# Per-tile arrival semaphores, a cap on loads in flight, and a new spread of the row gathers in the pipelined embedding and interaction kernel

A Trainium2 kernel in raw Bass, reviewed for correctness before it was run.

## The reference

~~~python
import numpy as np
import jax
import jax.numpy as jnp
def _softmax(x, axis=-1):
    return jax.nn.softmax(x, axis=axis)
def _gelu(x):
    return jax.nn.gelu(x, approximate=True)
def _silu(x):
    return jax.nn.silu(x)
def _sigmoid(x):
    return jax.nn.sigmoid(x)
def _layernorm(x, axis=-1, eps=1e-05):
    m = jnp.mean(x, axis=axis, keepdims=True)
    v = jnp.var(x, axis=axis, keepdims=True)
    return (x - m) / jnp.sqrt(v + eps)
def _scatter_add(tgt, idx, src, axis=0):
    return tgt.at[idx].add(src)
def _segment_sum(src, seg, n):
    return jax.ops.segment_sum(src, seg, n)
kernel_name = 'mk_dlrm_tower_d1_rec_r8_1f33e9'
def setup_inputs(seed: int=0):
    np.random.seed(seed)
    _w = jnp.asarray
    def _rec_inputs():
        import jax
        import jax.numpy as jnp
        _tk = jax.random.key(seed)
        dense_ctx = jax.random.normal(jax.random.fold_in(_tk, 190), (512, 16), jnp.float32)
        ids = jnp.stack([jax.random.randint(jax.random.fold_in(_tk, 200 + f), (512,), 0, v, jnp.int32) for f, v in enumerate([1250, 1250, 1250, 125000, 1000, 125000, 1000, 1000, 1250, 1000, 1000, 125000, 12500, 125000, 1000, 1000, 12500, 1250, 1250, 1250, 1000, 12500, 12500, 1250, 125000, 12500, 125000, 1250, 1250, 12500, 1250, 1250])], axis=1)
        tbl_0 = 0.05 * jax.random.normal(jax.random.fold_in(_tk, 500 + 0), (1250, 16), jnp.float32)
        tbl_1 = 0.05 * jax.random.normal(jax.random.fold_in(_tk, 500 + 1), (1250, 16), jnp.float32)
        tbl_2 = 0.05 * jax.random.normal(jax.random.fold_in(_tk, 500 + 2), (1250, 16), jnp.float32)
        tbl_3 = 0.05 * jax.random.normal(jax.random.fold_in(_tk, 500 + 3), (125000, 16), jnp.float32)
        tbl_4 = 0.05 * jax.random.normal(jax.random.fold_in(_tk, 500 + 4), (1000, 16), jnp.float32)
        tbl_5 = 0.05 * jax.random.normal(jax.random.fold_in(_tk, 500 + 5), (125000, 16), jnp.float32)
        tbl_6 = 0.05 * jax.random.normal(jax.random.fold_in(_tk, 500 + 6), (1000, 16), jnp.float32)
        tbl_7 = 0.05 * jax.random.normal(jax.random.fold_in(_tk, 500 + 7), (1000, 16), jnp.float32)
        tbl_8 = 0.05 * jax.random.normal(jax.random.fold_in(_tk, 500 + 8), (1250, 16), jnp.float32)
        tbl_9 = 0.05 * jax.random.normal(jax.random.fold_in(_tk, 500 + 9), (1000, 16), jnp.float32)
        tbl_10 = 0.05 * jax.random.normal(jax.random.fold_in(_tk, 500 + 10), (1000, 16), jnp.float32)
        tbl_11 = 0.05 * jax.random.normal(jax.random.fold_in(_tk, 500 + 11), (125000, 16), jnp.float32)
        tbl_12 = 0.05 * jax.random.normal(jax.random.fold_in(_tk, 500 + 12), (12500, 16), jnp.float32)
        tbl_13 = 0.05 * jax.random.normal(jax.random.fold_in(_tk, 500 + 13), (125000, 16), jnp.float32)
        tbl_14 = 0.05 * jax.random.normal(jax.random.fold_in(_tk, 500 + 14), (1000, 16), jnp.float32)
        tbl_15 = 0.05 * jax.random.normal(jax.random.fold_in(_tk, 500 + 15), (1000, 16), jnp.float32)
        tbl_16 = 0.05 * jax.random.normal(jax.random.fold_in(_tk, 500 + 16), (12500, 16), jnp.float32)
        tbl_17 = 0.05 * jax.random.normal(jax.random.fold_in(_tk, 500 + 17), (1250, 16), jnp.float32)
        tbl_18 = 0.05 * jax.random.normal(jax.random.fold_in(_tk, 500 + 18), (1250, 16), jnp.float32)
        tbl_19 = 0.05 * jax.random.normal(jax.random.fold_in(_tk, 500 + 19), (1250, 16), jnp.float32)
        tbl_20 = 0.05 * jax.random.normal(jax.random.fold_in(_tk, 500 + 20), (1000, 16), jnp.float32)
        tbl_21 = 0.05 * jax.random.normal(jax.random.fold_in(_tk, 500 + 21), (12500, 16), jnp.float32)
        tbl_22 = 0.05 * jax.random.normal(jax.random.fold_in(_tk, 500 + 22), (12500, 16), jnp.float32)
        tbl_23 = 0.05 * jax.random.normal(jax.random.fold_in(_tk, 500 + 23), (1250, 16), jnp.float32)
        tbl_24 = 0.05 * jax.random.normal(jax.random.fold_in(_tk, 500 + 24), (125000, 16), jnp.float32)
        tbl_25 = 0.05 * jax.random.normal(jax.random.fold_in(_tk, 500 + 25), (12500, 16), jnp.float32)
        tbl_26 = 0.05 * jax.random.normal(jax.random.fold_in(_tk, 500 + 26), (125000, 16), jnp.float32)
        tbl_27 = 0.05 * jax.random.normal(jax.random.fold_in(_tk, 500 + 27), (1250, 16), jnp.float32)
        tbl_28 = 0.05 * jax.random.normal(jax.random.fold_in(_tk, 500 + 28), (1250, 16), jnp.float32)
        tbl_29 = 0.05 * jax.random.normal(jax.random.fold_in(_tk, 500 + 29), (12500, 16), jnp.float32)
        tbl_30 = 0.05 * jax.random.normal(jax.random.fold_in(_tk, 500 + 30), (1250, 16), jnp.float32)
        tbl_31 = 0.05 * jax.random.normal(jax.random.fold_in(_tk, 500 + 31), (1250, 16), jnp.float32)
        _rk = jax.random.fold_in(_tk, 7)
        W_top1 = 0.0693375 * jax.random.normal(jax.random.fold_in(_tk, 801), (208, 512), jnp.float32)
        W_top2 = 0.0441942 * jax.random.normal(jax.random.fold_in(_tk, 802), (512, 256), jnp.float32)
        W_top3 = 0.0625 * jax.random.normal(jax.random.fold_in(_tk, 803), (256, 1), jnp.float32)
        b_top1 = jnp.zeros((512,), jnp.float32)
        b_top2 = jnp.zeros((256,), jnp.float32)
        return (dense_ctx, ids, tbl_0, tbl_1, tbl_2, tbl_3, tbl_4, tbl_5, tbl_6, tbl_7, tbl_8, tbl_9, tbl_10, tbl_11, tbl_12, tbl_13, tbl_14, tbl_15, tbl_16, tbl_17, tbl_18, tbl_19, tbl_20, tbl_21, tbl_22, tbl_23, tbl_24, tbl_25, tbl_26, tbl_27, tbl_28, tbl_29, tbl_30, tbl_31, W_top1, b_top1, W_top2, b_top2, W_top3)
    dense_ctx, ids, tbl_0, tbl_1, tbl_2, tbl_3, tbl_4, tbl_5, tbl_6, tbl_7, tbl_8, tbl_9, tbl_10, tbl_11, tbl_12, tbl_13, tbl_14, tbl_15, tbl_16, tbl_17, tbl_18, tbl_19, tbl_20, tbl_21, tbl_22, tbl_23, tbl_24, tbl_25, tbl_26, tbl_27, tbl_28, tbl_29, tbl_30, tbl_31, W_top1, b_top1, W_top2, b_top2, W_top3 = _rec_inputs()
    def _L0_rec_setup():
        import jax, jax.numpy as jnp
        import numpy as np
        B, M, D = (2048, 32, 16)
        LAYERS = [64, 64, 64]
        key = jax.random.key(seed)
        ks = jax.random.split(key, 4)
        inp = {'embeddings': jax.random.normal(ks[0], (B, M, D), dtype=jnp.float32)}
        hk_1 = M
        for i, hk in enumerate(LAYERS):
            scale = (2.0 / (M * hk_1 + hk)) ** 0.5
            inp[f'W{i}'] = jax.random.normal(ks[i + 1], (M, hk_1, hk), dtype=jnp.float32) * scale
            hk_1 = hk
        return inp
    _L0_rec_all = _L0_rec_setup()
    _L0_rec_in = {k: v for k, v in _L0_rec_all.items() if k in ('W0', 'W1', 'W2')}
    del _L0_rec_all
    return {'dense_ctx': dense_ctx, 'ids': ids, 'tbl_0': tbl_0, 'tbl_1': tbl_1, 'tbl_2': tbl_2, 'tbl_3': tbl_3, 'tbl_4': tbl_4, 'tbl_5': tbl_5, 'tbl_6': tbl_6, 'tbl_7': tbl_7, 'tbl_8': tbl_8, 'tbl_9': tbl_9, 'tbl_10': tbl_10, 'tbl_11': tbl_11, 'tbl_12': tbl_12, 'tbl_13': tbl_13, 'tbl_14': tbl_14, 'tbl_15': tbl_15, 'tbl_16': tbl_16, 'tbl_17': tbl_17, 'tbl_18': tbl_18, 'tbl_19': tbl_19, 'tbl_20': tbl_20, 'tbl_21': tbl_21, 'tbl_22': tbl_22, 'tbl_23': tbl_23, 'tbl_24': tbl_24, 'tbl_25': tbl_25, 'tbl_26': tbl_26, 'tbl_27': tbl_27, 'tbl_28': tbl_28, 'tbl_29': tbl_29, 'tbl_30': tbl_30, 'tbl_31': tbl_31, 'W_top1': W_top1, 'b_top1': b_top1, 'W_top2': W_top2, 'b_top2': b_top2, 'W_top3': W_top3, 'L0_rec_W0': _L0_rec_in['W0'], 'L0_rec_W1': _L0_rec_in['W1'], 'L0_rec_W2': _L0_rec_in['W2']}
def reference(dense_ctx, ids, tbl_0, tbl_1, tbl_2, tbl_3, tbl_4, tbl_5, tbl_6, tbl_7, tbl_8, tbl_9, tbl_10, tbl_11, tbl_12, tbl_13, tbl_14, tbl_15, tbl_16, tbl_17, tbl_18, tbl_19, tbl_20, tbl_21, tbl_22, tbl_23, tbl_24, tbl_25, tbl_26, tbl_27, tbl_28, tbl_29, tbl_30, tbl_31, W_top1, b_top1, W_top2, b_top2, W_top3, L0_rec_W0, L0_rec_W1, L0_rec_W2):
    import jax
    import jax.numpy as jnp
    def _L0_rec_ref(embeddings, W0, W1, W2):
        import jax, jax.numpy as jnp
        import numpy as np
        B, M, D = (2048, 32, 16)
        LAYERS = [64, 64, 64]
        x0 = embeddings
        xk = x0
        outs = []
        for W in (W0, W1, W2):
            xk = jax.nn.relu(jnp.einsum('bmd,bhd,mhk->bkd', x0, xk, W))
            outs.append(jnp.sum(xk, axis=2))
        return jnp.concatenate(outs, axis=1)
    e = jnp.stack([tbl_0[ids[:, 0]], tbl_1[ids[:, 1]], tbl_2[ids[:, 2]], tbl_3[ids[:, 3]], tbl_4[ids[:, 4]], tbl_5[ids[:, 5]], tbl_6[ids[:, 6]], tbl_7[ids[:, 7]], tbl_8[ids[:, 8]], tbl_9[ids[:, 9]], tbl_10[ids[:, 10]], tbl_11[ids[:, 11]], tbl_12[ids[:, 12]], tbl_13[ids[:, 13]], tbl_14[ids[:, 14]], tbl_15[ids[:, 15]], tbl_16[ids[:, 16]], tbl_17[ids[:, 17]], tbl_18[ids[:, 18]], tbl_19[ids[:, 19]], tbl_20[ids[:, 20]], tbl_21[ids[:, 21]], tbl_22[ids[:, 22]], tbl_23[ids[:, 23]], tbl_24[ids[:, 24]], tbl_25[ids[:, 25]], tbl_26[ids[:, 26]], tbl_27[ids[:, 27]], tbl_28[ids[:, 28]], tbl_29[ids[:, 29]], tbl_30[ids[:, 30]], tbl_31[ids[:, 31]]], axis=1)
    z = _L0_rec_ref(e, L0_rec_W0, L0_rec_W1, L0_rec_W2)
    z = z.reshape(z.shape[0], -1)
    h = jnp.concatenate([z, dense_ctx], axis=1)
    h = jnp.maximum(h @ W_top1 + b_top1, 0.0)
    h = jnp.maximum(h @ W_top2 + b_top2, 0.0)
    y = h @ W_top3
    return y
_drawn_inputs = setup_inputs
def setup_inputs(seed=0):
    import zlib
    import numpy as np
    out = dict(_drawn_inputs(seed))
    spreads = {'b_top1': (0.0, 2.0), 'b_top2': (0.0, 0.8)}
    factors = {'tbl_0': 8.0,
     'tbl_1': 8.0,
     'tbl_2': 8.0,
     'tbl_3': 8.0,
     'tbl_4': 8.0,
     'tbl_5': 8.0,
     'tbl_6': 8.0,
     'tbl_7': 8.0,
     'tbl_8': 8.0,
     'tbl_9': 8.0,
     'tbl_10': 8.0,
     'tbl_11': 8.0,
     'tbl_12': 8.0,
     'tbl_13': 8.0,
     'tbl_14': 8.0,
     'tbl_15': 8.0,
     'tbl_16': 8.0,
     'tbl_17': 8.0,
     'tbl_18': 8.0,
     'tbl_19': 8.0,
     'tbl_20': 8.0,
     'tbl_21': 8.0,
     'tbl_22': 8.0,
     'tbl_23': 8.0,
     'tbl_24': 8.0,
     'tbl_25': 8.0,
     'tbl_26': 8.0,
     'tbl_27': 8.0,
     'tbl_28': 8.0,
     'tbl_29': 8.0,
     'tbl_30': 8.0,
     'tbl_31': 8.0,
     'L0_rec_W0': 3.779,
     'L0_rec_W1': 8.0,
     'L0_rec_W2': 8.0,
     'dense_ctx': 8.0}
    for name, (base, spread) in spreads.items():
        noise = np.random.default_rng([zlib.crc32(name.encode()), seed]).standard_normal(out[name].shape)
        drawn = base * np.exp(spread * noise) if base else spread * noise
        out[name] = jnp.asarray(drawn.astype(out[name].dtype))
    for name, factor in factors.items():
        out[name] = (out[name] * factor).astype(out[name].dtype)
    return out
~~~

## The kernel before

This version passed the check below.

~~~python
from contextlib import ExitStack
import concourse.bass as bass
from concourse import mybir
F32 = mybir.dt.float32
I32 = mybir.dt.int32
ALU = mybir.AluOpType
ACT = mybir.ActivationFunctionType
AX_X = mybir.AxisListType.X
P = 128
BATCH, FIELDS, DIM, HID = 512, 32, 16, 64
CHUNK = 32
N = CHUNK * DIM
PAIR = 2 * N
STREAMS = 2
GROUPS = BATCH // (2 * CHUNK * STREAMS)
PAIRS = GROUPS * STREAMS
MREP = 4
HROWS = P // MREP
TILES = FIELDS // MREP
HHALF = HID // HROWS
L0TILES = 5
QUART = 4
GATHERS = 2 * CHUNK // QUART
F_TOP1, F_TOP2 = 512, 256
PROLOGUE = [(0, 0), (1, 0), (0, 1), (1, 1), (2, 0)]
BODY = [(0, 0), (2, 1), (0, 1), (1, 0), (1, 1), (2, 0)]
END = [(2, 1)]
ALL_STEPS = len(PROLOGUE) + (GROUPS - 1) * len(BODY) + len(END)
ZRING = 3
PRING = 4
POOL_T = 2
PROLOGUE_GATHERS = {1: (0, 0, 8), 2: (0, 8, 16), 3: (1, 0, 8), 4: (1, 8, 16)}
BODY_GATHERS = {1: (0, 0, 8), 3: (0, 8, 16), 4: (1, 0, 8), 5: (1, 8, 16)}
def vector_units(layer):
    if layer == 0:
        return [(0, 0, 2), (0, 2, 2), (0, 4, 1)]
    return [(g, t, 2) for g in range(HHALF) for t in range(0, TILES - POOL_T, 2)]
def pool_units(layer):
    return [] if layer == 0 else [(g, t) for g in range(HHALF) for t in range(TILES - POOL_T, TILES)]
def tensor_order(layer):
    v, p = len(vector_units(layer)), len(pool_units(layer))
    if not p:
        return [("v", n) for n in range(v)]
    order, done = [], 0
    for n in range(v):
        while done < p and done * v < n * p:
            order.append(("p", done))
            done += 1
        if n == v - 1:
            order += [("p", m) for m in range(done, p)]
        order.append(("v", n))
    return order
SIZE = {
    "steps": lambda layer: 1,
    "vector": lambda layer: len(vector_units(layer)),
    "pool": lambda layer: len(pool_units(layer)),
    "relayed": lambda layer: 1 if layer == 0 else HHALF,
}
def total(what, steps):
    return sum(SIZE[what](layer) for layer, _ in steps)
class Section:
    def __init__(self, steps, g):
        self.steps, self.g = steps, g
    def before(self, what, k):
        if self.steps is PROLOGUE:
            return total(what, self.steps[:k])
        return total(what, PROLOGUE) + (self.g - 1) * total(what, BODY) + total(what, self.steps[:k])
    def slot(self, what, k, ring):
        assert total(what, BODY) % ring == 0
        ahead = [] if self.steps is PROLOGUE else PROLOGUE
        return (total(what, ahead) + total(what, self.steps[:k])) % ring
    def group(self, k):
        if self.steps is PROLOGUE:
            return 0
        return self.g - 1 if self.steps[k] == (2, 1) else self.g
    def relay_count(self, k):
        return 2 * self.group(k) + self.steps[k][0]
def table_rows(shapes):
    first, at = [], 0
    for rows in shapes:
        first.append(at)
        at += rows
    return first, at
def cin_dlrm(nc, table, ids, first_row, w0a, w0b, w1, w2, wt1, bt1, wt2, bt2, wt3, dense, out):
    with ExitStack() as ctx:
        def sb(name, shape, dt=F32):
            return ctx.enter_context(nc.sbuf_tensor(name, shape, dt))
        def ps(name, shape):
            return ctx.enter_context(nc.psum_tensor(name, shape, F32))
        def sem(name):
            return ctx.enter_context(nc.semaphore(name))
        fields_dram = [nc.dram_tensor(f"fields{s}", (2 * FIELDS, PAIR), F32).ap() for s in range(STREAMS)]
        ids_sb = sb("ids_sb", [P, PAIRS * GATHERS], I32)
        first_sb = sb("first_sb", [P, GATHERS], I32)
        index = [sb(f"index{s}", [P, GATHERS], I32) for s in range(STREAMS)]
        gathered = [sb(f"gathered{s}", [P, GATHERS, DIM]) for s in range(STREAMS)]
        own = [sb(f"own{s}", [P, PAIR]) for s in range(STREAMS)]
        rotated = [sb(f"rotated{s}", [P, L0TILES, PAIR]) for s in range(STREAMS)]
        fields = [sb(f"fields_sb{s}", [P, TILES, PAIR]) for s in range(STREAMS)]
        hidden = [sb(f"hidden{s}", [P, HHALF, PAIR]) for s in range(STREAMS)]
        relu_out = [sb(f"relu_out{n}", [P, N]) for n in range(2)]
        vz = sb("vz", [P, ZRING, 2, PAIR])
        pz = sb("pz", [P, PRING, PAIR])
        w0a_sb = sb("w0a_sb", [P, L0TILES * HID])
        w0b_sb = sb("w0b_sb", [P, L0TILES * HID])
        w_sb = [sb("w0_sb", [P, L0TILES, HID]),
                sb("w1_sb", [P, HHALF * TILES, HID]), sb("w2_sb", [P, HHALF * TILES, HID])]
        feats = [sb(f"feats{layer}", [P, PAIRS, CHUNK]) for layer in range(3)]
        stack01 = sb("stack01", [P, BATCH])
        stack2 = sb("stack2", [P, BATCH])
        wt1_sb = sb("wt1_sb", [P, F_TOP1])
        wt1d_sb = sb("wt1d_sb", [P, F_TOP1])
        wt2_sb = sb("wt2_sb", [P, F_TOP1 // P, F_TOP2])
        wt3_sb = sb("wt3_sb", [P, F_TOP2 // P])
        bt1_sb = sb("bt1_sb", [P, F_TOP1 // P])
        bt2_sb = sb("bt2_sb", [P, F_TOP2 // P])
        top1 = vz[:, 0, :, :].rearrange("p a (m n) -> p (a m) n", n=BATCH)
        top2 = vz[:, 1, 0, :].rearrange("p (m n) -> p m n", n=BATCH)
        y_sb = vz[0:1, 2, 0, 0:BATCH]
        factor = [ps(f"factor{n}", [P, PAIR]) for n in range(2)]
        acc = ps("acc", [P, 2, N])
        spare = ps("spare", [P, 2, N])
        ids_in = sem("ids_in")
        index_ready = sem("index_ready")
        rows_in = [sem(f"rows_in{s}") for s in range(STREAMS)]
        scratch_in = [sem(f"scratch_in{s}") for s in range(STREAMS)]
        own_in = [sem(f"own_in{s}") for s in range(STREAMS)]
        rotated_in = [[sem(f"rotated_in{s}_{u}") for u in range(len(vector_units(0)))] for s in range(STREAMS)]
        fields_in = [sem(f"fields_in{s}") for s in range(STREAMS)]
        w0_in, w0_ready, w1_in, w2_in = sem("w0_in"), sem("w0_ready"), sem("w1_in"), sem("w2_in")
        top_in, stack01_in, stack2_in = sem("top_in"), sem("stack01_in"), sem("stack2_in")
        factor_ready = sem("factor_ready")
        vz_ready, vz_used = sem("vz_ready"), sem("vz_used")
        pz_ready, pz_used = sem("pz_ready"), sem("pz_used")
        relu_done, sums_done = sem("relu_done"), sem("sums_done")
        relayed = [sem(f"relayed{s}") for s in range(STREAMS)]
        top1_ps, top1_done = sem("top1_ps"), sem("top1_done")
        top2_ps, top2_done = sem("top2_ps"), sem("top2_done")
        y_ps, y_done, out_done = sem("y_ps"), sem("y_done"), sem("out_done")
        def top1_bank(m):
            return factor[m // 2][:, (m % 2) * N:(m % 2 + 1) * N]
        block = ctx.enter_context(nc.Block())
        @block.sync
        def _(sp):
            sp.dma_start(ids_sb[:, :], ids).then_inc(ids_in, 16)
            sp.dma_start(first_sb[:, :], first_row).then_inc(ids_in, 16)
            sp.dma_start(w0a_sb[:, :], w0a).then_inc(w0_in, 16)
            sp.dma_start(w0b_sb[:, :], w0b).then_inc(w0_in, 16)
            sp.dma_start(w_sb[1][:, :, :], w1).then_inc(w1_in, 16)
            sp.dma_start(w_sb[2][:, :, :], w2).then_inc(w2_in, 16)
            def held(value, name):
                register = sp.alloc_register(f"sp_{name}")
                sp.reg_mov(register, value)
                return sp.snap(register)
            def counts(s, g, section):
                values = {"rows": 16 * GATHERS * (g + 1), "scratch": 32 * (g + 1)}
                if section is not None:
                    values["read"] = 16 * TILES * g
                    last = Section(PROLOGUE, 0) if section is PROLOGUE else Section(BODY, g - 1)
                    values["rotated_used"] = last.before("vector", last.steps.index((0, s)) + 1)
                    layer2 = last if s == 0 else Section(BODY, g)
                    k = layer2.steps.index((2, s)) + 1
                    values["fields_used"] = layer2.before("vector", k)
                    values["fields_used_pool"] = layer2.before("pool", k)
                return {name: v if isinstance(v, int) else held(v, f"{name}{s}") for name, v in values.items()}
            def spread(s, value):
                sp.wait_ge(rows_in[s], value["rows"])
                if "read" in value:
                    sp.wait_ge(fields_in[s], value["read"])
                for half in (fields_dram[s][0:FIELDS, :], fields_dram[s][FIELDS:2 * FIELDS, :]):
                    sp.dma_start(half.rearrange("m (q x) -> (m q) x", q=QUART),
                                 gathered[s][:, :, :].rearrange("p b d -> p (b d)")).then_inc(scratch_in[s], 16)
                sp.wait_ge(scratch_in[s], value["scratch"])
                if "rotated_used" in value:
                    sp.wait_ge(vz_ready, value["rotated_used"])
                span = fields_dram[s]
                sp.dma_start(own[s][:, :],
                             span[0:FIELDS, None, :].broadcast_to([FIELDS, MREP, PAIR])).then_inc(own_in[s], 16)
                for t in range(L0TILES):
                    turn = bass.AP(span.tensor, span.offset + MREP * t * PAIR,
                                   [[PAIR, FIELDS], [PAIR, MREP], [1, PAIR]])
                    sp.dma_start(rotated[s][:, t, :], turn).then_inc(rotated_in[s][t // 2], 16)
            def spread_fields(s, value):
                span = fields_dram[s]
                if "fields_used" in value:
                    sp.wait_ge(vz_ready, value["fields_used"])
                    sp.wait_ge(pz_ready, value["fields_used_pool"])
                for t in range(TILES):
                    each = bass.AP(span.tensor, span.offset + MREP * t * PAIR,
                                   [[0, HROWS], [PAIR, MREP], [1, PAIR]])
                    sp.dma_start(fields[s][:, t, :], each).then_inc(fields_in[s], 16)
            for s in range(STREAMS):
                spread(s, counts(s, 0, None))
                spread_fields(s, counts(s, 0, None))
            sp.dma_start(wt1_sb[:, :], wt1[0:2 * HID, :]).then_inc(top_in, 16)
            sp.dma_start(wt1d_sb[0:HID + DIM, :], wt1[2 * HID:3 * HID + DIM, :]).then_inc(top_in, 16)
            sp.dma_start(stack2[HID:HID + DIM, :], dense).then_inc(top_in, 16)
            sp.dma_start(wt2_sb[:, :, :], wt2.rearrange("(m p) n -> p m n", p=P)).then_inc(top_in, 16)
            sp.dma_start(wt3_sb[:, :], wt3).then_inc(top_in, 16)
            sp.dma_start(bt1_sb[:, :], bt1).then_inc(top_in, 16)
            sp.dma_start(bt2_sb[:, :], bt2).then_inc(top_in, 16)
            def next_group(values):
                for s in range(STREAMS):
                    spread(s, values[s])
                for s in range(STREAMS):
                    spread_fields(s, values[s])
            next_group([counts(s, 1, PROLOGUE) for s in range(STREAMS)])
            with sp.Fori(2, GROUPS) as g:
                next_group([counts(s, g, BODY) for s in range(STREAMS)])
            half_cols = BATCH // 2
            for layer in range(2):
                k = BODY.index((layer, 1))
                sp.wait_ge(sums_done, Section(BODY, GROUPS - 1).before("steps", k + 1))
                for ab in range(2):
                    sp.dma_start(stack01[layer * HID:(layer + 1) * HID, ab * half_cols:(ab + 1) * half_cols],
                                 feats[layer][ab * HID:(ab + 1) * HID, :, :].rearrange("p c j -> p (c j)")) \
                      .then_inc(stack01_in, 16)
            sp.wait_ge(sums_done, ALL_STEPS)
            for ab in range(2):
                sp.dma_start(stack2[0:HID, ab * half_cols:(ab + 1) * half_cols],
                             feats[2][ab * HID:(ab + 1) * HID, :, :].rearrange("p c j -> p (c j)")) \
                  .then_inc(stack2_in, 16)
        @block.gpsimd
        def _(pool):
            def start_gathers(s, g):
                pair = STREAMS * g + s
                nc.gpsimd.tensor_tensor(index[s][:, :], ids_sb[:, bass.ds(pair * GATHERS, GATHERS)],
                                        first_sb[:, :], ALU.add).then_inc(index_ready, 1)
                pool.wait_ge(index_ready, pair + 1)
            def gather(s, i):
                nc.gpsimd.indirect_dma_start(
                    gathered[s][:, i, :], None, table,
                    bass.IndirectOffsetOnAxis(ap=index[s][:, i:i + 1], axis=0)).then_inc(rows_in[s], 16)
            def products(section, k, plan):
                layer, s = section.steps[k]
                n0, slot0 = section.before("pool", k), section.slot("pool", k, PRING)
                units = pool_units(layer)
                if units:
                    pool.wait_ge(relayed[s], 64 * section.relay_count(k))
                    if layer == 1:
                        pool.wait_ge(fields_in[s], 16 * TILES * (section.group(k) + 1))
                gs, i0, i1 = plan if plan else (0, 0, 0)
                if plan and i0 == 0:
                    g = 1 if section.steps is PROLOGUE else section.g + 1
                    pool.wait_ge(scratch_in[gs], 32 * g)
                    start_gathers(gs, g)
                steps = max(len(units), 1)
                for u in range(steps):
                    if u < len(units):
                        g, t = units[u]
                        pool.wait_ge(pz_used, n0 + u + 1)
                        slot = (slot0 + u) % PRING
                        nc.gpsimd.tensor_tensor(pz[:, slot, :], fields[s][:, t, :], hidden[s][:, g, :],
                                                ALU.mult).then_inc(pz_ready, 1)
                    for i in range(i0 + (i1 - i0) * u // steps, i0 + (i1 - i0) * (u + 1) // steps):
                        gather(gs, i)
            pool.wait_ge(ids_in, 32)
            for s in range(STREAMS):
                start_gathers(s, 0)
                for i in range(GATHERS):
                    gather(s, i)
            for k in range(len(PROLOGUE)):
                products(Section(PROLOGUE, 0), k, PROLOGUE_GATHERS.get(k))
            with pool.Fori(1, GROUPS - 1) as g:
                for k in range(len(BODY)):
                    products(Section(BODY, g), k, BODY_GATHERS.get(k))
            for k in range(len(BODY)):
                products(Section(BODY, GROUPS - 1), k, None)
            products(Section(END, GROUPS), 0, None)
        @block.vector
        def _(dve):
            dve.wait_ge(w0_in, 32)
            nc.vector.tensor_tensor(w_sb[0][:, :, :].rearrange("p t k -> p (t k)"), w0a_sb[:, :], w0b_sb[:, :],
                                    ALU.add).then_inc(w0_ready, 1)
            def products(section, k):
                layer, s = section.steps[k]
                n0, slot0 = section.before("vector", k), section.slot("vector", k, ZRING)
                f0, fslot0 = section.before("relayed", k), section.slot("relayed", k, 2)
                if layer == 1:
                    dve.wait_ge(fields_in[s], 16 * TILES * (section.group(k) + 1))
                at = -1
                for u, (g, t, nt) in enumerate(vector_units(layer)):
                    if g != at:
                        dve.wait_ge(factor_ready, f0 + g + 1)
                        at = g
                    if layer == 0:
                        dve.wait_ge(rotated_in[s][u], 16 * nt * (section.group(k) + 1))
                    if section.steps is not PROLOGUE or n0 + u >= ZRING:
                        dve.wait_ge(vz_used, n0 + u - ZRING + 1)
                    slot, fslot = (slot0 + u) % ZRING, (fslot0 + g) % 2
                    src = rotated[s] if layer == 0 else fields[s]
                    nc.vector.tensor_tensor(vz[:, slot, 0:nt, :], src[:, t:t + nt, :],
                                            factor[fslot][:, None, :].broadcast_to([P, nt, PAIR]),
                                            ALU.mult).then_inc(vz_ready, 1)
            def dim_sums(layer, s, g, n, slot):
                dve.wait_ge(relu_done, n + 1)
                nc.vector.tensor_reduce(feats[layer][:, bass.ds(STREAMS * g + s, 1), :],
                                        relu_out[slot][:, :].rearrange("p (a b d) -> p a b d", a=1, d=DIM),
                                        op=ALU.add, axis=AX_X).then_inc(sums_done, 1)
            def sums_of(section, k):
                layer, s = section.steps[k]
                dim_sums(layer, s, section.group(k), section.before("steps", k), section.slot("steps", k, 2))
            def sums_before(section):
                n, slot = section.before("steps", 0) - 1, (section.slot("steps", 0, 2) + 1) % 2
                dim_sums(2, 0, section.g - 1, n, slot)
            for k in range(len(PROLOGUE)):
                products(Section(PROLOGUE, 0), k)
                if k:
                    sums_of(Section(PROLOGUE, 0), k - 1)
            with dve.Fori(1, GROUPS) as g:
                for k in range(len(BODY)):
                    products(Section(BODY, g), k)
                    if k:
                        sums_of(Section(BODY, g), k - 1)
                    else:
                        sums_before(Section(BODY, g))
            products(Section(END, GROUPS), 0)
            sums_before(Section(END, GROUPS))
            sums_of(Section(END, GROUPS), 0)
        @block.scalar
        def _(act):
            def put_factor(section, k):
                layer, s = section.steps[k]
                f0, fslot0 = section.before("relayed", k), section.slot("relayed", k, 2)
                for g in range(SIZE["relayed"](layer)):
                    if section.steps is not PROLOGUE or f0 + g >= 2:
                        act.wait_ge(vz_ready, slot_free(section, k, g))
                    if layer == 0:
                        act.wait_ge(own_in[s], 16 * (section.group(k) + 1))
                        src = own[s][:, :]
                    else:
                        act.wait_ge(relayed[s], 64 * section.relay_count(k))
                        src = hidden[s][:, g, :]
                    nc.scalar.activation(factor[(fslot0 + g) % 2][:, :], src, ACT.Copy).then_inc(factor_ready, 1)
            def slot_free(section, k, g):
                start = section.before("vector", k)
                if g == 1:
                    return start
                layer = section.steps[k - 1][0] if k else 2
                halves = [h for h, _, _ in vector_units(layer)]
                return start - (halves.count(1) if 1 in halves else len(halves))
            def relu(section, k):
                layer, s = section.steps[k]
                n, slot = section.before("steps", k), section.slot("steps", k, 2)
                act.wait_ge(vz_used, section.before("vector", k + 1))
                if section.steps is not PROLOGUE or n >= 2:
                    act.wait_ge(sums_done, n - 1)
                nc.scalar.activation(relu_out[slot][:, :], acc[:, slot, :], ACT.Relu).then_inc(relu_done, 1)
                if layer < 2:
                    act.wait_ge(relu_done, n + 1)
                    for g in range(HHALF):
                        for ab in range(2):
                            row = ab * HID + g * HROWS
                            act.dma_start(hidden[s][:, g, ab * N:(ab + 1) * N],
                                          relu_out[slot][row:row + HROWS, None, :]
                                          .broadcast_to([HROWS, MREP, N])).then_inc(relayed[s], 16)
            put_factor(Section(PROLOGUE, 0), 0)
            for k in range(len(PROLOGUE)):
                section = Section(PROLOGUE, 0)
                after = (section, k + 1) if k + 1 < len(PROLOGUE) else (Section(BODY, 1), 0)
                needs_this = after[0].steps[after[1]] == (PROLOGUE[k][0] + 1, PROLOGUE[k][1])
                if not needs_this:
                    put_factor(*after)
                relu(section, k)
                if needs_this:
                    put_factor(*after)
            with act.Fori(1, GROUPS - 1) as g:
                for k in range(len(BODY)):
                    if k + 1 < len(BODY):
                        put_factor(Section(BODY, g), k + 1)
                    else:
                        put_factor(Section(BODY, g + 1), 0)
                    relu(Section(BODY, g), k)
            for k in range(len(BODY)):
                if k + 1 < len(BODY):
                    put_factor(Section(BODY, GROUPS - 1), k + 1)
                else:
                    put_factor(Section(END, GROUPS), 0)
                relu(Section(BODY, GROUPS - 1), k)
            relu(Section(END, GROUPS), 0)
            act.wait_ge(top_in, 112)
            for m in range(F_TOP1 // P):
                act.wait_ge(top1_ps, m + 1)
                nc.scalar.activation(top1[:, m, :], top1_bank(m),
                                     ACT.Relu, bias=bt1_sb[:, m:m + 1]).then_inc(top1_done, 1)
            for m in range(F_TOP2 // P):
                act.wait_ge(top2_ps, m + 1)
                nc.scalar.activation(top2[:, m, :], spare[:, m, :], ACT.Relu,
                                     bias=bt2_sb[:, m:m + 1]).then_inc(top2_done, 1)
            act.wait_ge(y_ps, 1)
            nc.scalar.activation(y_sb, acc[0:1, 0, :], ACT.Copy).then_inc(y_done, 1)
            act.wait_ge(y_done, 1)
            for ab in range(2):
                act.dma_start(out.rearrange("(c a j) o -> o a c j", a=2, j=CHUNK)[:, ab, :, :],
                              y_sb[:, ab * (BATCH // 2):(ab + 1) * (BATCH // 2)]
                              .rearrange("o (c j) -> o c j", j=CHUNK)).then_inc(out_done, 16)
            act.wait_ge(out_done, 32)
        @block.tensor
        def _(pe):
            pe.sem_inc(pz_used, PRING)
            def contract(section, k):
                layer, s = section.steps[k]
                n = section.before("steps", k)
                v0, vslot0 = section.before("vector", k), section.slot("vector", k, ZRING)
                p0, pslot0 = section.before("pool", k), section.slot("pool", k, PRING)
                bank = section.slot("steps", k, 2)
                if section.steps is not PROLOGUE or n >= 2:
                    pe.wait_ge(relu_done, n - 1)
                order = tensor_order(layer)
                for at, (who, u) in enumerate(order):
                    if who == "v":
                        g, t, nt = vector_units(layer)[u]
                        pe.wait_ge(vz_ready, v0 + u + 1)
                        slot = (vslot0 + u) % ZRING
                        pieces = [(g * TILES + t + j, vz[:, slot, j, :]) for j in range(nt)]
                    else:
                        g, t = pool_units(layer)[u]
                        pe.wait_ge(pz_ready, p0 + u + 1)
                        pieces = [(g * TILES + t, pz[:, (pslot0 + u) % PRING, :])]
                    for j, (kt, z) in enumerate(pieces):
                        start = at == 0 and j == 0
                        stop = at == len(order) - 1 and j == len(pieces) - 1
                        for ab in range(2):
                            last = nc.tensor.matmul(acc[ab * HID:(ab + 1) * HID, bank, :],
                                                    w_sb[layer][:, kt, :], z[:, ab * N:(ab + 1) * N],
                                                    start=start, stop=stop)
                    last.then_inc(vz_used if who == "v" else pz_used, 1)
            pe.wait_ge(w0_ready, 1)
            contract(Section(PROLOGUE, 0), 0)
            pe.wait_ge(w1_in, 16)
            pe.wait_ge(w2_in, 16)
            for k in range(1, len(PROLOGUE)):
                contract(Section(PROLOGUE, 0), k)
            with pe.Fori(1, GROUPS) as g:
                for k in range(len(BODY)):
                    contract(Section(BODY, g), k)
            contract(Section(END, GROUPS), 0)
            pe.wait_ge(top_in, 112)
            pe.wait_ge(stack01_in, 64)
            pe.wait_ge(vz_ready, Section(END, GROUPS).before("vector", 1))
            for m in range(F_TOP1 // P):
                nc.tensor.matmul(top1_bank(m), wt1_sb[:, m * P:(m + 1) * P], stack01[:, :], start=True, stop=False)
            pe.wait_ge(stack2_in, 32)
            for m in range(F_TOP1 // P):
                nc.tensor.matmul(top1_bank(m), wt1d_sb[0:HID + DIM, m * P:(m + 1) * P], stack2[0:HID + DIM, :],
                                 start=False, stop=True).then_inc(top1_ps, 1)
            for m in range(F_TOP2 // P):
                for j in range(F_TOP1 // P):
                    if m == 0:
                        pe.wait_ge(top1_done, j + 1)
                    last = nc.tensor.matmul(spare[:, m, :], wt2_sb[:, j, m * P:(m + 1) * P],
                                            top1[:, j, :], start=j == 0, stop=j == F_TOP1 // P - 1)
                last.then_inc(top2_ps, 1)
            for m in range(F_TOP2 // P):
                pe.wait_ge(top2_done, m + 1)
                last = nc.tensor.matmul(acc[0:1, 0, :], wt3_sb[:, m:m + 1], top2[:, m, :],
                                        start=m == 0, stop=m == F_TOP2 // P - 1)
            last.then_inc(y_ps, 1)
def kernel(**inputs):
    import numpy as np
    import concourse.bacc as bacc
    from concourse.bass_utils import run_bass_kernel_spmd
    tables = [inputs[f"tbl_{f}"] for f in range(FIELDS)]
    first, _ = table_rows([t.shape[0] for t in tables])
    table = np.concatenate([np.asarray(t) for t in tables], axis=0)
    ids = np.asarray(inputs["ids"]).reshape(PAIRS, QUART, GATHERS, FIELDS).transpose(3, 1, 0, 2)
    ids = np.ascontiguousarray(ids.reshape(P, PAIRS * GATHERS))
    first_row = np.repeat(np.repeat(np.array(first, np.int32), QUART)[:, None], GATHERS, axis=1)
    w0 = np.asarray(inputs["L0_rec_W0"])
    w0a = np.zeros((FIELDS, MREP, L0TILES, HID), w0.dtype)
    w0b = np.zeros((FIELDS, MREP, L0TILES, HID), w0.dtype)
    h = np.arange(FIELDS)
    for r in range(FIELDS // 2 + 1):
        w0a[:, r % MREP, r // MREP] = w0[h, (h + r) % FIELDS]
        if 0 < r < FIELDS // 2:
            w0b[:, r % MREP, r // MREP] = w0[(h + r) % FIELDS, h]
    def upper(w):
        w = np.asarray(w).reshape(TILES, MREP, HHALF, HROWS, HID).transpose(3, 1, 2, 0, 4)
        return np.ascontiguousarray(w.reshape(P, HHALF * TILES, HID))
    def columns(v, tiles):
        return np.ascontiguousarray(np.asarray(v).reshape(tiles, P).T)
    dense = np.asarray(inputs["dense_ctx"]).reshape(PAIRS, 2, CHUNK, DIM).transpose(3, 1, 0, 2)
    arrays = {
        "table": table, "ids": ids, "first_row": first_row,
        "w0a": w0a.reshape(P, -1), "w0b": w0b.reshape(P, -1),
        "w1": upper(inputs["L0_rec_W1"]), "w2": upper(inputs["L0_rec_W2"]),
        "wt1": np.asarray(inputs["W_top1"]), "bt1": columns(inputs["b_top1"], F_TOP1 // P),
        "wt2": np.asarray(inputs["W_top2"]), "bt2": columns(inputs["b_top2"], F_TOP2 // P),
        "wt3": columns(inputs["W_top3"], F_TOP2 // P),
        "dense": np.ascontiguousarray(dense.reshape(DIM, BATCH)),
    }
    nc = bacc.Bacc("TRN2", target_bir_lowering=False, num_devices=1)
    arrays = {f"in_{k}": np.ascontiguousarray(v) for k, v in arrays.items()}
    args = [nc.dram_tensor(k, v.shape, mybir.dt.from_np(v.dtype), kind="ExternalInput").ap()
            for k, v in arrays.items()]
    out = nc.dram_tensor("out_y", (BATCH, 1), F32, kind="ExternalOutput").ap()
    cin_dlrm(nc, *args, out)
    r = run_bass_kernel_spmd(nc, [arrays], core_ids=[0])
    return r.results[0]["out_y"]
~~~

## The change

The change lets each consumer wait only for the tile it is about to read: `rotated_in` and `fields_in` become one semaphore per stream and tile. The SP queue now keeps about two large loads in flight (`IN_FLIGHT = 2`), waiting for an earlier load before it issues the next. A Pool step may now carry gathers of both streams, and the body's gathers are spread as 10, 10, 8 and 4 over steps 1, 3, 4 and 5. The arithmetic and the matmul order stay as they were.

~~~diff
--- before.py
+++ after.py
@@ -28,10 +28,11 @@
 ALL_STEPS = len(PROLOGUE) + (GROUPS - 1) * len(BODY) + len(END)
 ZRING = 3
 PRING = 4
 POOL_T = 2
-PROLOGUE_GATHERS = {1: (0, 0, 8), 2: (0, 8, 16), 3: (1, 0, 8), 4: (1, 8, 16)}
-BODY_GATHERS = {1: (0, 0, 8), 3: (0, 8, 16), 4: (1, 0, 8), 5: (1, 8, 16)}
+PROLOGUE_GATHERS = {1: [(0, 0, 8)], 2: [(0, 8, 16)], 3: [(1, 0, 8)], 4: [(1, 8, 16)]}
+BODY_GATHERS = {1: [(0, 0, 10)], 3: [(0, 10, 16), (1, 0, 4)], 4: [(1, 4, 12)], 5: [(1, 12, 16)]}
+IN_FLIGHT = 2
 def vector_units(layer):
     if layer == 0:
         return [(0, 0, 2), (0, 2, 2), (0, 4, 1)]
     return [(g, t, 2) for g in range(HHALF) for t in range(0, TILES - POOL_T, 2)]
@@ -124,10 +125,10 @@
         index_ready = sem("index_ready")
         rows_in = [sem(f"rows_in{s}") for s in range(STREAMS)]
         scratch_in = [sem(f"scratch_in{s}") for s in range(STREAMS)]
         own_in = [sem(f"own_in{s}") for s in range(STREAMS)]
-        rotated_in = [[sem(f"rotated_in{s}_{u}") for u in range(len(vector_units(0)))] for s in range(STREAMS)]
-        fields_in = [sem(f"fields_in{s}") for s in range(STREAMS)]
+        rotated_in = [[sem(f"rotated_in{s}_{t}") for t in range(L0TILES)] for s in range(STREAMS)]
+        fields_in = [[sem(f"fields_in{s}_{t}") for t in range(TILES)] for s in range(STREAMS)]
         w0_in, w0_ready, w1_in, w2_in = sem("w0_in"), sem("w0_ready"), sem("w1_in"), sem("w2_in")
         top_in, stack01_in, stack2_in = sem("top_in"), sem("stack01_in"), sem("stack2_in")
         factor_ready = sem("factor_ready")
         vz_ready, vz_used = sem("vz_ready"), sem("vz_used")
@@ -152,11 +153,11 @@
                 register = sp.alloc_register(f"sp_{name}")
                 sp.reg_mov(register, value)
                 return sp.snap(register)
             def counts(s, g, section):
-                values = {"rows": 16 * GATHERS * (g + 1), "scratch": 32 * (g + 1)}
+                values = {"rows": 16 * GATHERS * (g + 1), "scratch": 32 * (g + 1), "loaded": 16 * (g + 1)}
                 if section is not None:
-                    values["read"] = 16 * TILES * g
+                    values["read"] = 16 * g
                     last = Section(PROLOGUE, 0) if section is PROLOGUE else Section(BODY, g - 1)
                     values["rotated_used"] = last.before("vector", last.steps.index((0, s)) + 1)
                     layer2 = last if s == 0 else Section(BODY, g)
                     k = layer2.steps.index((2, s)) + 1
@@ -165,9 +166,10 @@
                 return {name: v if isinstance(v, int) else held(v, f"{name}{s}") for name, v in values.items()}
             def spread(s, value):
                 sp.wait_ge(rows_in[s], value["rows"])
                 if "read" in value:
-                    sp.wait_ge(fields_in[s], value["read"])
+                    for t in range(TILES - IN_FLIGHT, TILES):
+                        sp.wait_ge(fields_in[s][t], value["read"])
                 for half in (fields_dram[s][0:FIELDS, :], fields_dram[s][FIELDS:2 * FIELDS, :]):
                     sp.dma_start(half.rearrange("m (q x) -> (m q) x", q=QUART),
                                  gathered[s][:, :, :].rearrange("p b d -> p (b d)")).then_inc(scratch_in[s], 16)
                 sp.wait_ge(scratch_in[s], value["scratch"])
@@ -175,21 +177,27 @@
                     sp.wait_ge(vz_ready, value["rotated_used"])
                 span = fields_dram[s]
                 sp.dma_start(own[s][:, :],
                              span[0:FIELDS, None, :].broadcast_to([FIELDS, MREP, PAIR])).then_inc(own_in[s], 16)
+                sent = [own_in[s]]
                 for t in range(L0TILES):
                     turn = bass.AP(span.tensor, span.offset + MREP * t * PAIR,
                                    [[PAIR, FIELDS], [PAIR, MREP], [1, PAIR]])
-                    sp.dma_start(rotated[s][:, t, :], turn).then_inc(rotated_in[s][t // 2], 16)
+                    if len(sent) >= IN_FLIGHT:
+                        sp.wait_ge(sent[-IN_FLIGHT], value["loaded"])
+                    sp.dma_start(rotated[s][:, t, :], turn).then_inc(rotated_in[s][t], 16)
+                    sent.append(rotated_in[s][t])
             def spread_fields(s, value):
                 span = fields_dram[s]
                 if "fields_used" in value:
                     sp.wait_ge(vz_ready, value["fields_used"])
                     sp.wait_ge(pz_ready, value["fields_used_pool"])
                 for t in range(TILES):
                     each = bass.AP(span.tensor, span.offset + MREP * t * PAIR,
                                    [[0, HROWS], [PAIR, MREP], [1, PAIR]])
-                    sp.dma_start(fields[s][:, t, :], each).then_inc(fields_in[s], 16)
+                    if t >= IN_FLIGHT:
+                        sp.wait_ge(fields_in[s][t - IN_FLIGHT], value["loaded"])
+                    sp.dma_start(fields[s][:, t, :], each).then_inc(fields_in[s][t], 16)
             for s in range(STREAMS):
                 spread(s, counts(s, 0, None))
                 spread_fields(s, counts(s, 0, None))
             sp.dma_start(wt1_sb[:, :], wt1[0:2 * HID, :]).then_inc(top_in, 16)
@@ -236,38 +244,39 @@
                 n0, slot0 = section.before("pool", k), section.slot("pool", k, PRING)
                 units = pool_units(layer)
                 if units:
                     pool.wait_ge(relayed[s], 64 * section.relay_count(k))
-                    if layer == 1:
-                        pool.wait_ge(fields_in[s], 16 * TILES * (section.group(k) + 1))
-                gs, i0, i1 = plan if plan else (0, 0, 0)
-                if plan and i0 == 0:
-                    g = 1 if section.steps is PROLOGUE else section.g + 1
-                    pool.wait_ge(scratch_in[gs], 32 * g)
-                    start_gathers(gs, g)
+                for gs, i0, _ in plan:
+                    if i0 == 0:
+                        g = 1 if section.steps is PROLOGUE else section.g + 1
+                        pool.wait_ge(scratch_in[gs], 32 * g)
+                        start_gathers(gs, g)
+                todo = [(gs, i) for gs, i0, i1 in plan for i in range(i0, i1)]
                 steps = max(len(units), 1)
                 for u in range(steps):
                     if u < len(units):
                         g, t = units[u]
+                        if layer == 1:
+                            pool.wait_ge(fields_in[s][t], 16 * (section.group(k) + 1))
                         pool.wait_ge(pz_used, n0 + u + 1)
                         slot = (slot0 + u) % PRING
                         nc.gpsimd.tensor_tensor(pz[:, slot, :], fields[s][:, t, :], hidden[s][:, g, :],
                                                 ALU.mult).then_inc(pz_ready, 1)
-                    for i in range(i0 + (i1 - i0) * u // steps, i0 + (i1 - i0) * (u + 1) // steps):
+                    for gs, i in todo[len(todo) * u // steps:len(todo) * (u + 1) // steps]:
                         gather(gs, i)
             pool.wait_ge(ids_in, 32)
             for s in range(STREAMS):
                 start_gathers(s, 0)
                 for i in range(GATHERS):
                     gather(s, i)
             for k in range(len(PROLOGUE)):
-                products(Section(PROLOGUE, 0), k, PROLOGUE_GATHERS.get(k))
+                products(Section(PROLOGUE, 0), k, PROLOGUE_GATHERS.get(k, []))
             with pool.Fori(1, GROUPS - 1) as g:
                 for k in range(len(BODY)):
-                    products(Section(BODY, g), k, BODY_GATHERS.get(k))
+                    products(Section(BODY, g), k, BODY_GATHERS.get(k, []))
             for k in range(len(BODY)):
-                products(Section(BODY, GROUPS - 1), k, None)
-            products(Section(END, GROUPS), 0, None)
+                products(Section(BODY, GROUPS - 1), k, [])
+            products(Section(END, GROUPS), 0, [])
         @block.vector
         def _(dve):
             dve.wait_ge(w0_in, 32)
             nc.vector.tensor_tensor(w_sb[0][:, :, :].rearrange("p t k -> p (t k)"), w0a_sb[:, :], w0b_sb[:, :],
@@ -275,17 +284,17 @@
             def products(section, k):
                 layer, s = section.steps[k]
                 n0, slot0 = section.before("vector", k), section.slot("vector", k, ZRING)
                 f0, fslot0 = section.before("relayed", k), section.slot("relayed", k, 2)
-                if layer == 1:
-                    dve.wait_ge(fields_in[s], 16 * TILES * (section.group(k) + 1))
                 at = -1
                 for u, (g, t, nt) in enumerate(vector_units(layer)):
                     if g != at:
                         dve.wait_ge(factor_ready, f0 + g + 1)
                         at = g
-                    if layer == 0:
-                        dve.wait_ge(rotated_in[s][u], 16 * nt * (section.group(k) + 1))
+                    arrived = [rotated_in, fields_in, fields_in][layer][s]
+                    for tile in range(t, t + nt):
+                        if layer < 2 and g == 0:
+                            dve.wait_ge(arrived[tile], 16 * (section.group(k) + 1))
                     if section.steps is not PROLOGUE or n0 + u >= ZRING:
                         dve.wait_ge(vz_used, n0 + u - ZRING + 1)
                     slot, fslot = (slot0 + u) % ZRING, (fslot0 + g) % 2
                     src = rotated[s] if layer == 0 else fields[s]
~~~

## The check

The check is the build for the chip, then a run in the instruction-level simulator with its race detector on. The run must end, and the outputs must be finite and agree with the reference within bounds. The ways it can end:

A. it passes
B. a data race: two accesses to the same memory (SBUF, PSUM or DRAM) that nothing orders, a PSUM bank conflict among them
C. a semaphore race: a wait that different increments can meet, or an increment or clear that is not ordered with a wait and can change what the wait sees
D. deadlock or hang: instructions wait on each other for ever, whether the build finds the cycle, the simulator stops, or the run times out
E. NaN or inf turns up in an output or on the way
F. wrong values: finite, but they differ from the reference by more than the check allows
G. a read of memory that was never written or still holds another tile's data, or an access out of bounds
H. the build refuses the kernel: no space, an operand or instruction that the hardware rules do not allow, or a check of the builder such as low-precision accumulation
I. the chip stops the program with an error

## The review, before the run

Constants: GROUPS = 4, TILES = 8, L0TILES = 5, GATHERS = 16. The Pool loop runs g = 1, 2. The SP loop runs g = 2, 3 after two unrolled groups, 0 and 1.

**`fields_dram` reuse (highest risk).** SP used to wait for all eight field loads before rewriting the scratch. Now `for t in range(TILES - IN_FLIGHT, TILES)` waits only for tiles 6 and 7, at 16*g. Tiles 0 to 5 of that group were already waited for by SP in `spread_fields`, through `fields_in[s][t - IN_FLIGHT]` for t = 2..7. All eight reads are therefore covered.

The own load is waited for at t = 1, and rotated tiles 0 to 2 at t = 2..4. Rotated tiles 3 and 4 have no direct SP wait.
- Stream 0: DVE waits for them in body step 0. SP's `spread_fields(1, g)` then waits for `vz_ready` through step 1, before `spread(0, g+1)`.
- Stream 1: `spread(1, g+1)` needs all 16 gathers in `rows_in[1]`. Twelve are issued at steps 4 and 5, after Pool waited for `relayed[1]` of layer 0. The four gathers moved to step 3 do not weaken this, because the wait asks for the full total.

**Early gathers of stream 1.** Step 3 calls `start_gathers(1, g+1)` behind `pool.wait_ge(scratch_in[gs], 32 * g)`, which is 32*(section.g+1).
- Reuse of `gathered[1]` and `index[1]` is safe: that count means the scratch writes have read the old rows, and SP had first waited for every old gather.
- Deadlock: this wait needs SP to reach `spread(1, g)`. SP needs gathers from the previous body, field loads of the previous group, and `vz_ready` from the previous body's layer 0. Nothing there needs Pool step 3 or later. The same holds for g = 1 with the prologue's gathers.
- The order of starts is still (0,g), (1,g), so `index_ready >= pair + 1` stays exact.

**Gather counts.** Stream 0 gets 10 + 6 and stream 1 gets 4 + 8 + 4, which is 16 each. The slices of `todo` by `len(todo) * u // steps` meet end to end, and ten over four units gives 2, 3, 2, 3. The final body and END receive empty plans.

**Consumer waits.** DVE layer 0 waits for rotated tiles 0 to 4, each before the unit that reads it. DVE layer 1 with g == 0 waits for field tiles 0 to 5, the only ones it reads; half 1 and layer 2 come later on the same engine. Pool layer 1 waits for tiles 6 and 7, the only ones it reads, and its layer 2 follows.

**Counts.** Each per-tile semaphore and `own_in` gain 16 per group, so `16 * (group + 1)` and `loaded` both match. `loaded` is set in every call, including `section is None`. The SP waits depend only on DMAs SP has already issued, so they cannot form a cycle.

**Semaphore races.** The next increment of a field semaphore follows the `fields_used` and `fields_used_pool` waits. The next increment of a rotated semaphore follows `rotated_used`. No earlier wait can be met by a later group's increment.

**WAR on SBUF tiles.** The guards on `rotated`, `own` and `fields` are unchanged. `hidden`, `vz`, `pz`, `factor` and the accumulator banks keep their protocols. The moved gathers touch none of them.

**Resources.** The arrays give 10 + 16 semaphores in place of 6 + 2, for a total near 57. The Trainium skill's main page gives 256 per core. SP holds 14 snapped values in its loop instead of 12; a register limit there is the one thing the text cannot close.

**Numerics and shapes.** Access patterns, weights and accumulation order are untouched.

Least trusted place: the unwaited rotated tiles 3 and 4 against the next scratch write. That ordering is transitive, through DVE, PE, ACT and Pool.

A 90%, B 3%, C 2%, D 2%, E 0.3%, F 0.7%, G 0.5%, H 1.3%, I 0.2%

Forecast: A.

## The result

The version passed the check.

## Which parts matter

Each of these was run through the same check:

- the change without its part at lines 179 to 182 (from `for t in range(L0TILES):`) of the kernel before: failed with a semaphore race ("SemaphoreRace: DVE (I-849) waits for semaphore $108 rotated_in0_0 >= 16, which can be met by SP (I-63) (incremented it to 16) and also by SP (I-64) (incremented it to 32): on hardware the wait may pass after either.")

## Why

The place that a run tests is the arrival count of the rotated tiles. `rotated_in` now holds one semaphore per tile, and DVE waits `dve.wait_ge(arrived[tile], 16 * (section.group(k) + 1))` for each tile of a unit. That is exact only if one DMA per group increments each semaphore, which `.then_inc(rotated_in[s][t], 16)` gives.

With the old loop left in place, the index was `t // 2`. Tiles 0 and 1 of stream 0 then both raised `rotated_in0_0`, to 16 and to 32, and DVE's wait for 16 could be met by either. The run failed with that message.

The old code was sound with `t // 2` because its wait asked for `16 * nt`, the full sum for the unit. Under `t // 2`, semaphores 3 and 4 would also never be raised, so DVE would wait for ever on tile 3. That is read from the code; the run reported the race instead.

The left-out part held the SP throttle as well as the new index. The message speaks to the index only, so it does not show that the throttle is needed for correctness.

**Field tiles.** The pattern is the same: `.then_inc(fields_in[s][t], 16)`, one DMA per tile per group. DVE's units cover tiles 0 to 5 and wait in half 0 of layer 1. Pool's units cover tiles 6 and 7 and wait in layer 1. Half 1 and layer 2 come later on the same engine, and the next refill is held by `fields_used` and `fields_used_pool`. Skipping the wait in half 0 of layer 1 as well would have let a consumer read a tile too early (not run).

**Rewrite of `fields_dram`.** Field reads 0 to 5 are waited for by SP through `fields_in[s][t - IN_FLIGHT]`, and 6 and 7 by the loop at the head of `spread`. There is a second path for 6 and 7: Pool waits for them in layer 1 before it issues the last gathers of that stream, and SP waits for all of those in `rows_in[s]`. No run shows whether the direct wait could be dropped.

Among the rotated loads, SP waits for tiles 0 to 2 and never for 3 and 4. The order for those runs through other engines. DVE waits for all five, PE uses the products, ACT relays the result, Pool waits `relayed[s]` in layer 1 and then issues gathers. SP needs the full `16 * GATHERS * (g + 1)` rows before it rewrites the scratch.

This holds in the prologue, where stream 0's gathers start at step 1, step `(1, 0)`, and stream 1's at step 3, step `(1, 1)`. It holds in the body, where stream 0 has six gathers at step 3 and stream 1 has twelve at steps 4 and 5. If all gathers of a stream were issued before its layer 1 step, this path would be lost (not run).

**Gathers.** Stream 0 gets 10 + 6 and stream 1 gets 4 + 8 + 4, so 16 each. A gap in the ranges would leave SP waiting on `rows_in` for ever (not run). `start_gathers(1, ...)` now sits in step 3, still after stream 0's in step 1, so the `pair + 1` waits stay exact. Its `scratch_in` wait needs SP only as far as `spread(1, g)`, which depends on the prologue or earlier bodies and on loads SP has issued.

The evidence does not isolate the gather spread, the throttle or the field waits. For those, the pass shows that they hold and the code gives the reason.

## On a chip

The pass does not tell whether the cap on loads and the moved gathers save time on a chip; nothing shown measures that. For correctness, the Trainium skill's page "DMA: Bandwidth & Descriptors" reports stale data on trn2 when two DMAs in flight shared a semaphore and only part of their sum was awaited, so the rule that the failed run broke matters on hardware too.

## The review in hindsight

The forecast was right. The deciding step was "Each per-tile semaphore and `own_in` gain 16 per group, so `16 * (group + 1)` and `loaded` both match", which is the property that the run with the old rotated loop lost.

One step has a gap. For stream 0's rotated tiles 3 and 4 the review relied on "SP's `spread_fields(1, g)` then waits for `vz_ready` through step 1". For group 0 there is no such wait, because `counts(s, 0, None)` sets no `fields_used`. The order there comes from Pool: prologue step 1 waits `relayed[0]` before it issues stream 0's gathers, and SP needs those rows. The conclusion stands, but the first trip was not worked out.

The place it named as least trusted was held by the chain it described; no run left a part of that chain out.

## What to carry to other kernels

When a shared arrival semaphore is split into one per tile, change the allocation, the increment's index and every wait's index and threshold together. A wait for one DMA's 16 is exact if no other DMA can raise that semaphore before the wait is past, the next round's DMA included; if two DMAs of a round can be in flight on it together, the wait must ask for their full sum. Going through the loads and writing down which semaphore each one raises shows a mismatch at once, as with `t // 2` against a per-tile wait.
